# A change to a kernel

A Trainium2 kernel in raw Bass for eight cores. Each change is traced through the code before it is run; then its result is given, and at the end why.

## The inputs

From the reference program:

~~~python
kernel_name = 'mk_prb_d1_jaxref_2048_7d9f79'
def setup_inputs(seed: int = 0):
    np.random.seed(seed)
    _w = jnp.asarray
    def _L0_attn_setup():
        import jax, jax.numpy as jnp
        import numpy as np
        C = 8.0
        B, S, D = (4, 4096, 2048)
        key = jax.random.key(seed)
        k1, k2, k3, k4 = jax.random.split(key, 4)
        x = jax.random.normal(k1, (B, S, D), dtype=jnp.float32)
        std = 1.0 / np.sqrt(D)
        Wa = jax.random.normal(k2, (D, D), dtype=jnp.float32) * std
        Wx = jax.random.normal(k3, (D, D), dtype=jnp.float32) * std
        ba = jnp.zeros((D,), dtype=jnp.float32)
        bx = jnp.zeros((D,), dtype=jnp.float32)
        u = jax.random.uniform(k4, (D,), minval=0.9, maxval=0.999, dtype=jnp.float32)
        Lam = -jnp.log(u ** (-1.0 / C) - 1.0)
        return {'x': x, 'Wa': Wa, 'Wx': Wx, 'ba': ba, 'bx': bx, 'Lam': Lam}
    _L0_attn_in = _L0_attn_setup()
    def _L0_ffn_setup():
        import jax, jax.numpy as jnp
        import numpy as np
        RANK = 64
        SCALING = 1.0 / RANK
        TEMPERATURE = 1.0
        key = jax.random.key(seed)
        k_x, k_a, k_b, k_w = jax.random.split(key, 4)
        B_, S, D = (4, 2048, 2048)
        E, R, O = (8, RANK, 2048)
        x = jax.random.normal(k_x, (B_, S, D), dtype=jnp.float32)
        A = jax.random.normal(k_a, (E, R, D), dtype=jnp.float32) * (1.0 / np.sqrt(D))
        Bw = jax.random.normal(k_b, (E, O, R), dtype=jnp.float32) * 0.02
        Wr = jax.random.normal(k_w, (E, D), dtype=jnp.float32) * (1.0 / np.sqrt(D))
        br = jnp.zeros((E,), dtype=jnp.float32)
        return {'x': x, 'A': A, 'B': Bw, 'Wr': Wr, 'br': br}
    _L0_ffn_in = _L0_ffn_setup()
    _d = {
        "L0_attn_x": _L0_attn_in["x"],
        "L0_attn_Wa": _L0_attn_in["Wa"],
        "L0_attn_Wx": _L0_attn_in["Wx"],
        "L0_attn_ba": _L0_attn_in["ba"],
        "L0_attn_bx": _L0_attn_in["bx"],
        "L0_attn_Lam": _L0_attn_in["Lam"],
        "L0_ffn_A": _L0_ffn_in["A"],
        "L0_ffn_B": _L0_ffn_in["B"],
        "L0_ffn_Wr": _L0_ffn_in["Wr"],
        "L0_ffn_br": _L0_ffn_in["br"],
    }
    _x0 = _d["L0_attn_x"]
    _d["L0_attn_x"] = jax.random.normal(jax.random.fold_in(jax.random.key(seed), 1), (8, 2048, 2048), dtype=_x0.dtype)
    del _x0
    return _d
~~~

## The kernel

This version passes the check below. Parts that the changes do not touch are left out, as marked.

~~~python
import numpy as np
from contextlib import ExitStack
import concourse.bass as bass
import concourse.mybir as mybir
from concourse.bass_utils import run_bass_kernel_spmd
F32 = mybir.dt.float32
BF16 = mybir.dt.bfloat16
F16 = mybir.dt.float16
AF = mybir.ActivationFunctionType
ALU = mybir.AluOpType
AX = mybir.AxisListType.X
S = 2048
D = 2048
ER = 512
EPS = 1e-5
XS = 128.0
NC = 2
NR = 5
LA = 4
# ... lines 20 to 27 left out
class Queue:
    def __init__(self, sem):
        self.sem = sem
        self.items = []
        self.met = {}
    def need(self, toks):
        for t in toks:
            if t is None:
                continue
            if isinstance(t, list):
                self.need(t)
                continue
            sem, v = t
            if self.met.get(id(sem), 0) < v:
                self.met[id(sem)] = v
                self.items.append(("wait", sem.h, v))
    def op(self, name, *args, after=(), inc=True, **kw):
        self.need(after)
        if inc:
            tok = self.sem.bump(1)
            self.items.append(("op", name, args, kw, self.sem.h, 1))
            return tok
        self.items.append(("op", name, args, kw, None, 0))
        return None
    def dma(self, out, in_, sem, after=()):
        self.need(after)
        tok = sem.bump(16)
        self.items.append(("dma", out, in_, sem.h))
        return tok
# ... lines 57 to 61 left out
            "stt": lambda: e.scalar_tensor_tensor,
            "scan": lambda: e.tensor_tensor_scan,
            "copy": lambda: e.tensor_copy, "memset": lambda: e.memset,
# ... lines 65 to 70 left out
        for it in self.items:
# ... lines 72 to 79 left out
def build_nc():
    nc = bass.Bass("TRN2", target_bir_lowering=False)
    def din(name, shape, dt=F32):
        return nc.dram_tensor(name, shape, dt, kind="ExternalInput").ap()
    xin = din("x", [S, D])
    xT = din("xT", [D, S])
    wu = din("wu", [16, 4, 128, 1024])
    apk = din("apk", [D, ER])
    btu = din("btu", [16, 128, 512])
    wr_d = din("wr", [128, 128])
    ba_d = din("ba_t", [128, 16])
    bx_d = din("bx_t", [128, 16])
    lam_d = din("lam_t", [128, 16])
    brb_d = din("brb", [128, 32])
    id_d = din("ident", [128, 128])
# ... lines 95 to 100 stand in the diff
        return Sem(top.enter_context(nc.semaphore(name)))
    def sb(name, shape, dt=F32):
        return top.enter_context(nc.sbuf_tensor(name, shape, dt))
    ident = sb("identf", [128, 128])
    ones = sb("onesf", [128, 128])
    selr = sb("selrf", [128, 8])
    brb = sb("brbf", [128, 32])
    ba = sb("ba_s", [128, 16])
    bx = sb("bx_s", [128, 16])
    lam = sb("lam_s", [128, 16])
    cng = sb("cng", [128, 16])
    epsb = sb("epsb", [128, 1])
    wrhl = sb("wrhl", [128, 512], BF16)
# ... lines 114 to 121 stand in the diff
    g_pr = sb("g_pr", [128, 32])
    g_pm = sb("g_pm", [128, 32])
    g_c1 = sb("g_c1", [128, 32])
    g_c2 = sb("g_c2", [128, 32])
    g_g = sb("g_g", [128, 32])
    g_mx = sb("g_mx", [128, 4])
    g_sm = sb("g_sm", [128, 4])
    g_rc = sb("g_rc", [128, 4])
    g_tm = sb("g_tm", [128, 4])
    xh = [sb(f"xh{j}", [128, 4096], F16) for j in range(7)]
    xl = [sb(f"xl{j}", [128, 4096], F16) for j in range(7)]
# ... lines 133 to 139 stand in the diff
    PE = Queue(newsem("q_pe"))
    ACT = Queue(newsem("q_act"))
    DVE = Queue(newsem("q_dve"))
    POOL = Queue(newsem("q_pool"))
    SP = Queue(newsem("q_sp"))
    def xc(j, kt, lo=False):
        t = xl[j] if lo else xh[j]
        return t[:, kt * 512:kt * 512 + 512]
    def ks(kt):
        return slice(kt * 128, kt * 128 + 128)
    def tcols(c, tb):
        return slice(c * 1024 + tb * 512, c * 1024 + tb * 512 + 512)
    def half(t, j):
        return t[:, j * 512:j * 512 + 512]
    s_cst = newsem("s_cst")
# ... lines 155 to 160 stand in the diff
    s_stg = [newsem(f"s_stg{j}") for j in range(2)]
    x_ok = [[None] * 8 for _ in range(7)]
    x_free = [None] * 7
    row_free = [[None] * 8 for _ in range(7)]
# ... lines 165 to 171 stand in the diff
    for t, d in ((ident, id_d), (ones, on_d), (selr, sel_d), (brb, brb_d),
                 (ba, ba_d), (bx, bx_d), (lam, lam_d)):
        cst = ACT.dma(t[:], d, s_cst)
    wrf = ch[17]
    wr_ld = ACT.dma(wrf[:, 0:128], wr_d, s_ch[17])
    eps_ok = DVE.op("memset", epsb[:], EPS)
    e1 = ACT.op("activation", cng[:], lam[:], AF.Exp, scale=-1.0, after=[cst])
# ... lines 179 to 181 left out
    def wr_view(o):
        return bass.AP(wrhl, o, [[512, 128], [32, 16], [1, 8]])
    wr_src = bass.AP(wrf, 0, [[512, 128], [8, 16], [1, 8]])
    wr1 = ACT.op("activation", wr_view(0), wr_src, AF.Copy, after=[wr_ld, z])
    wr_ok = DVE.op("tensor_tensor", wr_view(8), wr_src, wr_view(0),
                   ALU.subtract, after=[wr_ld, wr1])
# ... lines 188 to 197 stand in the diff
            w.append(st_hist.get("aggr"))
        t = DVE.op("bn_stats", st6[:, 6 * j:6 * j + 6], buf, after=w)
        if j == 3:
            st_hist["aggr"] = DVE.op("bn_aggr", mv[c][:, 2 * i:2 * i + 2],
# ... lines 202 to 346 stand in the diff
        elif kt < 8:
            mh, ml, xt_ok = tmp_view(kt, False), tmp_view(kt, True), tmp_ok[kt]
        else:
            mh, ml, xt_ok = xc(6, kt - 8), xc(6, kt - 8, True), x_ok[6][kt - 8]
        h_mov.append((kt, mh, ml))
        for e in range(4):
            for i, (w, m) in enumerate(((hi, mh), (hi, ml), (lo, mh))):
                p = PE.op("matmul", bank[HB[e]][:], w[:, ks(e)], m,
                          start=(n == 0 and i == 0), stop=(n == 15 and i == 2),
                          skip_group_check=True,
                          after=[a_ok[n], xt_ok,
                                 bank_free[HB[e]] if n == 0 else None],
                          inc=(i == 2 and (e == 3 or n == 15)))
# ... lines 360 to 365 stand in the diff
                    k, m0, m1 = h_mov[n - 3 + g]
                    r = PE.op("matmul", bank[RB][32 * g:32 * g + 32, :],
                              wrhl[:, k * 32:k * 32 + 32], m1 if i else m0,
                              start=(n == 3 and i == 0),
                              stop=(n == 15 and i == 1),
                              skip_group_check=True, tile_position=(0, 32 * g),
                              after=[wr1, wr_ok,
                                     bank_free[RB] if n == 3 else None],
                              inc=(i == 1 and g == 3))
# ... lines 375 to 388 left out
        bank_free[RB] = [lg]
# ... lines 390 to 405 left out
        bank_free[gb] = [t]
# ... lines 407 to 437 left out
    def gated(c, tb, e, buf, free, h_ok, p, gb):
        i = e % 2
        hf = buf["H"][e]
        t = DVE.op("tensor_tensor", hf, hf, bank[gb][:], ALU.mult,
                   after=[h_ok[e], p])
        bank_free[gb] = [t]
# ... lines 444 to 450 stand in the diff
                    after=[h, q])
        free["SG"][i] = [s]
        hg_ok[c, e, tb] = s
        return [h, q, s]
    UNITS = 16
    ITEMS = [(0, "P1"), (0, "P2")]
    for u in range(UNITS):
# ... lines 458 to 463 left out
        ITEMS += [(u, "H2")] if y else []
        if u + 1 < UNITS:
            ITEMS.append((u + 1, "P1"))
        ITEMS += [(u, "H3")] if y else []
        ITEMS += [(u, "P3"), (u, "P4")]
        if u + 1 < UNITS:
            ITEMS.append((u + 1, "P2"))
# ... lines 471 to 477 stand in the diff
    def gate_phase(c, background):
        slot_n[0] = 0
        roles = {0: {"A11": 4, "A12": 5, "A21": 0, "A22": 1, "S1": 2, "S2": 3}}
        for u in range(UNITS):
            p = roles[u]
            roles[u + 1] = {"A11": p["S1"], "A12": p["A11"], "A21": p["A21"],
                            "A22": p["S2"], "S1": p["A12"], "S2": p["A22"]}
        ld, made, idle, split_tok, slot, prod, post = {}, {}, {}, {}, {}, {}, {}
        hg_ld = {}
        def load(u, name, free):
            blk = ("A11", "A12", "A21", "A22").index(name)
            r = roles[u][name]
            ld[u, name] = SP.dma(wf[r][:], wu[u, blk], s_wf[r],
                                 after=[free, wf_free[r]])
            wf_free[r] = []
        def combine(q):
            if q >= NP:
                return
            u, name = ITEMS[q]
            r = roles[u]
            if name == "P6":
                t = DVE.op("tensor_tensor", wf[r["S1"]][:], wf[r["A21"]][:],
                           wf[r["A22"]][:], ALU.add,
                           after=[ld[u, "A21"], ld[u, "A22"],
                                  idle.get((u, "S1")), wf_free[r["S1"]]])
                made[u, "S1"] = t
                made[u, "S2"] = DVE.op("tensor_tensor", wf[r["S2"]][:],
                                       wf[r["S1"]][:], wf[r["A11"]][:],
                                       ALU.subtract,
                                       after=[t, ld[u, "A11"],
                                              idle.get((u, "S2")),
                                              wf_free[r["S2"]]])
                wf_free[r["S1"]] = wf_free[r["S2"]] = []
            if name == "P7":
                made[u, "S3"] = DVE.op("tensor_tensor", wf[r["A21"]][:],
                                       wf[r["A11"]][:], wf[r["A21"]][:],
                                       ALU.subtract, after=[made[u, "S1"]])
            if name == "P3":
                made[u, "S4"] = DVE.op("tensor_tensor", wf[r["A12"]][:],
                                       wf[r["A12"]][:], wf[r["S2"]][:],
                                       ALU.subtract,
                                       after=[made[u, "S2"], split_tok[u, "P2"]])
        def prep(q):
# ... lines 521 to 533 left out
            src, ok = {"P1": ("A11", "A11"), "P2": ("A12", "A12"),
                       "P6": ("S2", "S2"), "P5": ("S1", "S1"),
                       "P7": ("A21", "S3"), "P3": ("A12", "S4"),
                       "P4": ("A22", "A22")}[name]
            tok = ld[u, ok] if ok[0] == "A" else made[u, ok]
# ... lines 539 to 545 stand in the diff
            if n >= UNITS:
                if name == "P4":
                    for x in range(6):
                        wf_free[x] = [h, p, made[u, "S4"]] + split_tok[u, "P3"]
                return
            if name == "P5":
# ... lines 552 to 560 left out
        def product(q):
            u, name = ITEMS[q]
            s = slot[q]
            hi, lo = ring[s][:, 0:1024], ring[s][:, 1024:2048]
            if name[0] == "H":
                kb = int(name[1])
                for o in range(2):
# ... lines 568 to 570 left out
                    for tb in range(2):
                        b = YBK[2 * o + tb]
                        mh, ml = half(hi, tb), half(lo, tb)
                        for i, (wt, m) in enumerate(((bh, mh), (bh, ml), (bl, mh))):
                            p = PE.op("matmul", bank[b][:], wt, m,
                                      start=(kb == 0 and i == 0),
                                      stop=(kb == 3 and i == 2),
                                      skip_group_check=True,
# ... lines 579 to 673 left out
        def finish(hp, blk):
# ... lines 675 to 680 left out
            outs.append((hp, blk, o))
        def stores():
            for hp, blk, o in outs:
                ht = hp + 8 * (blk // 2)
                r = RTB[blk]
                ch_free[r] = [SP.dma(out[ks(ht), tcols(c, blk % 2)], ch[r][:],
# ... lines 687 to 703 stand in the diff
            hp, isx = u // 2, u % 2
            h1, h2 = hp, hp + 8
            if name == "P1":
                copy_out(u, "P1", S1B)
            elif name == "P6":
                copy_out(u, "P6", S2B)
            elif name == "P7":
                copy_out(u, "P7", S1B)
            if not isx:
                if name == "P2":
                    t = add_out(u, "P2", S1B, AB[0])
                    a_t[0] = sig(AB[0], ch[AB[0]][:], ba, h1, t)
                    if hp > 0:
                        scan(hp - 1, 2)
# ... lines 718 to 740 stand in the diff
                    a_t[2] = t
                    for blk, ht in ((0, h1), (3, h2), (1, h1), (2, h2)):
                        a_t[blk] = ACT.op("activation", ch[AB[blk]][:],
# ... lines 744 to 749 stand in the diff
                for blk in range(4):
                    s_t[blk] = ACT.op("activation", ch[SB[blk]][:],
                                      ch[AB[blk]][:], AF.Square,
                                      after=[a_t[blk], ch_free[SB[blk]]])
                    ch_free[SB[blk]] = []
                i_t[0] = i_add
            elif name == "P6":
                for blk in range(4):
# ... lines 758 to 761 left out
                    s_t[blk] = ACT.op("activation", ch[SB[blk]][:],
                                      ch[SB[blk]][:], AF.Sqrt, scale=-1.0,
                                      bias=1.0, after=[s_t[blk]])
# ... lines 765 to 799 left out
        done = [0]
        def step(q):
            combine(q + LA + 1)
            product(q)
            prep(q + LA)
            after_product(q)
            background(q)
            done[0] = q + 1
# ... lines 808 to 1033 stand in the diff
    for b in range(4):
# ... lines 1035 to 1040 stand in the diff
            SP.run(sync)
        @blk.tensor
        def _(tensor):
            PE.run(tensor)
        @blk.scalar
        def _(scalar):
            ACT.run(scalar)
        @blk.vector
        def _(vector):
            DVE.run(vector)
        @blk.gpsimd
        def _(gpsimd):
# ... lines 1053 to 1055 left out
def _prep_shared(inputs):
# ... lines 1057 to 1059 left out
    A = np.asarray(inputs["L0_ffn_A"], f32)
# ... lines 1061 to 1100 left out
~~~

## The check

Each version is built for the chip and then run in the instruction-level simulator with its race detector on. The run must end, and the outputs must be finite and agree with the reference within bounds. A version can fail by a data race, a semaphore race, a deadlock, NaN or inf, wrong values, a read of memory that it has not written, or a refusal by the build. The simulator fills memory that was never written with NaN and refuses most reads of bytes that still belong to an earlier tile.

## Change 1, to the kernel above

~~~diff
--- before.py
+++ after.py
@@ -95,6 +95,8 @@
     on_d = din("ones", [128, 128])
     sel_d = din("selr", [128, 8])
     out = nc.dram_tensor("out", [D, S], F32, kind="ExternalOutput").ap()
+    ad = nc.dram_tensor("ad", [16, 128, 1024], BF16, kind="Internal").ap()
+    xnd = nc.dram_tensor("xnd", [D, 1024], F32, kind="Internal").ap()
     hgd = nc.dram_tensor("hgd", [2, 4, 128, 2048], BF16, kind="Internal").ap()
     top = ExitStack()
     def newsem(name):
@@ -114,8 +116,10 @@
     car = sb("car", [128, 16])
     st6 = sb("st6", [128, 24])
     mv = [sb(f"mv{c}", [128, 16]) for c in range(NC)]
-    sd = sb("sd", [128, 4])
-    rs = sb("rs", [128, 4])
+    sd = sb("sd", [128, 8])
+    rs = sb("rs", [128, 8])
+    rsx = sb("rsx", [128, 8])
+    nbx = sb("nbx", [128, 8])
     g_lt = sb("g_lt", [128, 32])
     g_ls = sb("g_ls", [128, 32])
     g_ex = sb("g_ex", [128, 32])
@@ -133,7 +137,7 @@
     ring = [sb(f"ring{j}", [128, 2048], BF16) for j in range(NR)]
     btb = sb("btb", [128, 2048], BF16)
     wf = [sb(f"wf{j}", [128, 1024]) for j in range(6)]
-    ch = [sb(f"ch{j}", [128, 512]) for j in range(18)]
+    ch = [sb(f"ch{j}", [128, 512]) for j in range(19)]
     aux = [sb(f"aux{j}", [128, 512]) for j in range(2)]
     bank = [top.enter_context(nc.psum_tensor(f"pb{j}", [128, 512], F32))
             for j in range(8)]
@@ -155,6 +159,9 @@
     s_wf = [newsem(f"s_wf{j}") for j in range(6)]
     s_wh = [newsem(f"s_wh{j}") for j in range(12)]
     s_ch = [newsem(f"s_ch{j}") for j in range(18)]
+    s_ar = [newsem(f"s_ar{j}") for j in range(16)]
+    s_ad = [newsem(f"s_ad{j}") for j in range(4)]
+    s_nd = [newsem(f"s_nd{j}") for j in range(2)]
     s_out = [newsem(f"s_out{j}") for j in range(4)]
     s_rg = [newsem(f"s_rg{j}") for j in range(NR)]
     s_aux = [newsem(f"s_aux{j}") for j in range(2)]
@@ -165,7 +172,7 @@
     hg_ok = {}
     wf_free = [[] for _ in range(6)]
     ring_free = [[] for _ in range(NR)]
-    ch_free = [[] for _ in range(18)]
+    ch_free = [[] for _ in range(19)]
     aux_free = [[], []]
     bank_free = [[] for _ in range(8)]
     btb_free = []
@@ -188,10 +195,6 @@
     ch_free[17] = [wr_ok]
     sq0 = ACT.op("activation", sd[:, 0:1], epsb[:], AF.Sqrt, after=[eps_ok])
     st_hist = {}
-    def stat_load(c, i, j, buf, sem, free):
-        row = c * 1024 + i * 128
-        return SP.dma(buf, xin[row:row + 128, j * 512:j * 512 + 512], sem,
-                      after=[free])
     def stat_sum(c, i, j, buf, ld):
         w = [ld]
         if j == 0:
@@ -202,145 +205,186 @@
                                      st6[:], after=[t])
             st_hist[(c, i)] = st_hist["aggr"]
         return t
-    BM, BR = 0, 2
-    def bcast_tile(c, tb, i, dgm, dgr, free):
-        k = 8 * tb + 2 * i
-        t = ACT.op("activation", sd[:, i:i + 1], mv[c][:, k + 1:k + 2], AF.Sqrt,
-                   bias=epsb[:], after=[st_hist[(c, 4 * tb + i)], sq0,
-                                        st_hist.get("dg")])
-        m = DVE.op("tensor_scalar", dgm[:, ks(i)], ident[:], mv[c][:, k:k + 1],
-                   None, ALU.mult, after=[cst, free, st_hist[(c, 4 * tb + i)]])
-        r = DVE.op("reciprocal", rs[:, i:i + 1], sd[:, i:i + 1], after=[t])
-        r = DVE.op("tensor_scalar", dgr[:, ks(i)], ident[:], rs[:, i:i + 1], XS,
-                   ALU.mult, ALU.mult, after=[r])
-        if i == 3:
-            st_hist["dg"] = r
-        PE.op("matmul", bank[BM][:, ks(i)], ones[:], dgm[:, ks(i)], start=True,
-              stop=True, skip_group_check=True, after=[cst, m, bank_free[BM]],
-              inc=False)
-        return PE.op("matmul", bank[BR][:, ks(i)], ones[:], dgr[:, ks(i)],
-                     start=True, stop=True, skip_group_check=True,
-                     after=[r, bank_free[BR]])
-    def bcast_end(p):
-        m = DVE.op("copy", aux[0][:], bank[BM][:], after=[p, aux_free[0]])
-        r = ACT.op("activation", aux[1][:], bank[BR][:], AF.Copy,
-                   after=[p, aux_free[1]])
-        bank_free[BM], bank_free[BR] = [m], [r]
+    BCM, BCR = ch[7], ch[18]
+    def bcast_diag(c, tb, free):
+        w = [st_hist[(c, 4 * tb + 3)], st_hist.get("dg"), cst, free]
+        var = bass.AP(mv[c], 8 * tb + 1, [[16, 128], [2, 4]])
+        t = ACT.op("activation", sd[:, 0:4], var, AF.Sqrt, bias=epsb[:], after=w)
+        r = DVE.op("reciprocal", rs[:, 0:4], sd[:, 0:4], after=[t])
+        for i in range(4):
+            k = 8 * tb + 2 * i
+            DVE.op("tensor_scalar", BCM[:, ks(i)], ident[:], mv[c][:, k:k + 1],
+                   None, ALU.mult, after=w)
+            r = DVE.op("tensor_scalar", BCR[:, ks(i)], ident[:], rs[:, i:i + 1],
+                       XS, ALU.mult, ALU.mult, after=[r])
+        st_hist["dg"] = r
+        return r
+    def bcast(dg):
+        for b, d in ((4, BCM), (5, BCR)):
+            for i in range(4):
+                p = PE.op("matmul", bank[b][:, ks(i)], ones[:], d[:, ks(i)],
+                          start=True, stop=True, skip_group_check=True,
+                          after=[cst, dg, bank_free[b]], inc=(i == 3))
+        m = DVE.op("copy", BCM[:], bank[4][:], after=[p])
+        r = ACT.op("activation", BCR[:], bank[5][:], AF.Copy, after=[p])
+        bank_free[4], bank_free[5] = [m], [r]
         return [m, r]
     wh = [half(wf[j // 2], j % 2) for j in range(12)]
-    CX = (13, 14, 15, 16, 17)
-    XB = {j: wh[j] for j in range(8)}
-    XB.update({12 + j: ch[b][:] for j, b in enumerate(CX)})
-    xb_sem = {j: s_wh[j] for j in range(8)}
-    xb_sem.update({12 + j: s_ch[b] for j, b in enumerate(CX)})
-    POOLS = [list(range(8)), list(range(8)) + [12, 13, 14, 15, 16],
-             [12, 13, 14, 15, 16, 4, 5, 6, 7]]
-    xb_free = {j: [] for j in XB}
-    xb_idle = list(XB)
-    def xb_next(pool):
-        b = next(j for j in xb_idle if j in POOLS[pool])
-        xb_idle.remove(b)
+    XB = wh[:8]
+    xb_free = {j: [] for j in range(8)}
+    xb_idle = list(range(8))
+    def xb_next():
+        b = xb_idle.pop(0)
         return b, XB[b]
     def xb_give(b, toks):
         xb_free[b] = list(toks)
         xb_idle.append(b)
-    def split(src, ready, j, kt, extra=()):
-        w = [ready, x_free[j], row_free[j][kt], list(extra)]
+    def split(src, ready, j, kt):
+        w = [ready, x_free[j], row_free[j][kt]]
         t = ACT.op("activation", xc(j, kt), src, AF.Copy, after=w)
-        p = POOL.op("tensor_tensor", xc(j, kt, True), src, xc(j, kt),
-                    ALU.subtract, after=w + [t])
+        p = DVE.op("tensor_tensor", xc(j, kt, True), src, xc(j, kt),
+                   ALU.subtract, after=w + [t])
         x_ok[j][kt] = [t, p]
         return [t, p]
-    def x_load(pool, c, tb, kt):
-        b, v = xb_next(pool)
-        ld = SP.dma(v, xT[ks(kt), tcols(c, tb)], xb_sem[b], after=[xb_free[b]])
-        return b, v, ld
-    def x_norm(v, ld, bc):
-        t = DVE.op("tensor_tensor", v, v, aux[0][:], ALU.subtract, after=[ld, bc])
-        return DVE.op("tensor_tensor", v, v, aux[1][:], ALU.mult, after=[t])
-    x1_ld = {}
-    def x_first_load(c, n):
-        x1_ld[n] = x_load(0, c, 0, KORD[n])
-    def x_first(c, n, bc):
-        kt = KORD[n]
-        b, v, ld = x1_ld[n]
-        t = x_norm(v, ld, bc)
-        xb_give(b, split(v, t, 0 if kt < 8 else 4, kt % 8))
-        aux_free[0] = aux_free[1] = [t]
     TMP = (3, 4, 5, 6, 7, 8, 9, 10)
     tmp_ok = [None] * 8
     chx = [t[:].bitcast(F16) for t in ch]
     def tmp_view(kt, lo):
         return half(chx[TMP[kt]], 1 if lo else 0)
-    held = {}
-    x2_ld = {}
-    def x_second_load(c, kt):
-        pool = 1 if kt < 6 else 2
-        x2_ld[kt] = (x_load(pool, c, 1, kt), x_load(pool, c, 1, kt + 8))
-    def x_second(c, kt, bc):
-        pool = 1 if kt < 6 else 2
-        (b1, B12, l1), (b2, B22, l2) = x2_ld[kt]
-        n1 = x_norm(B12, l1, bc)
-        n2 = x_norm(B22, l2, bc)
-        aux_free[0] = aux_free[1] = [n2]
+    def combos(kt, B12, n1, B22, n2):
         w = [n1, ch_free[TMP[kt]]]
         t = ACT.op("activation", tmp_view(kt, False), B12, AF.Copy, after=w)
-        p12 = POOL.op("tensor_tensor", tmp_view(kt, True), B12,
-                      tmp_view(kt, False), ALU.subtract, after=w + [t])
-        tmp_ok[kt] = [t, p12]
+        d12 = DVE.op("tensor_tensor", tmp_view(kt, True), B12,
+                     tmp_view(kt, False), ALU.subtract, after=w + [t])
+        tmp_ok[kt] = [t, d12]
         s22 = split(B22, n2, 6, kt)
-        b3, T1 = xb_next(pool)
+        b3, T1 = xb_next()
         q = DVE.op("tensor_tensor", T1, B12, xc(0, kt), ALU.subtract,
                    after=[n1, xb_free[b3], x_ok[0][kt]])
         q = DVE.op("tensor_tensor", T1, T1, xc(0, kt, True), ALU.subtract, after=[q])
-        sT1 = split(T1, q, 5, kt)
-        b4, T3 = xb_next(pool)
+        b4, T3 = xb_next()
         q3 = DVE.op("tensor_tensor", T3, B22, B12, ALU.subtract,
                     after=[n1, n2, xb_free[b4]])
-        xb_give(b1, [t, p12, q3])
-        b5, T2 = xb_next(pool)
+        sT1 = split(T1, q, 5, kt)
+        b5, T2 = xb_next()
         q2 = DVE.op("tensor_tensor", T2, B22, T1, ALU.subtract,
                     after=[n2, q, xb_free[b5]])
-        b6, X3 = xb_next(pool)
+        xb_give(b4, split(T3, q3, 2, kt))
+        xb_give(b3, sT1 + [q2])
+        b6, X3 = xb_next()
         q4 = DVE.op("tensor_tensor", X3, xc(4, kt), T2, ALU.subtract,
                     after=[q2, xb_free[b6], x_ok[4][kt]])
         q5 = DVE.op("tensor_tensor", X3, X3, xc(4, kt, True), ALU.add, after=[q4])
+        xb_give(b5, split(T2, q2, 1, kt) + [q4])
         xb_give(b6, split(X3, q5, 3, kt))
-        xb_give(b2, s22 + [q2])
-        xb_give(b3, sT1 + [q2])
-        held[kt] = (b4, T3, q3, b5, T2, q2, q4)
-    def x_third(kt):
-        b4, T3, q3, b5, T2, q2, q4 = held[kt]
-        xb_give(b5, split(T2, q2, 1, kt, [a_done[2 * kt]]) + [q4])
-        xb_give(b4, split(T3, q3, 2, kt, [a_done[2 * kt + 1]]))
+        return [t, d12, q3], s22 + [q2, q3]
+    XN = {0: (2, 5), 1: (1, 3)}
+    land_free = [[] for _ in range(6)]
+    land = {}
+    xn_ok = {}
+    tr_done = {}
+    def xn_tile(tb, i, hf):
+        t = (xh if i < 2 else xl)[XN[tb][hf]]
+        return bass.AP(t, 0, [[4096, 128], [1, 4096]]).bitcast(F32).rearrange(
+            "p (k c) -> p k c", k=8)[:, :, (i % 2) * 128:(i % 2) * 128 + 128]
+    def land_load(p):
+        f = p % 6
+        row = (p // 2) * 128
+        land[p] = SP.dma(wf[f][:], xin[row:row + 128,
+                                       (p % 2) * 1024:(p % 2) * 1024 + 1024],
+                         s_wf[f], after=[land_free[f]])
+    def norm_tile(i):
+        for j in range(4):
+            p = 2 * i + j // 2
+            a = stat_sum(0, i, j, half(wf[p % 6], j % 2), land[p])
+        a = st_hist[(0, i)]
+        t = ACT.op("activation", sd[:, i:i + 1], mv[0][:, 2 * i + 1:2 * i + 2],
+                   AF.Sqrt, bias=epsb[:], after=[a, sq0])
+        r = DVE.op("reciprocal", rs[:, i:i + 1], sd[:, i:i + 1], after=[t])
+        r = DVE.op("tensor_scalar", rsx[:, i:i + 1], rs[:, i:i + 1], XS, None,
+                   ALU.mult, after=[r])
+        r = DVE.op("stt", nbx[:, i:i + 1], mv[0][:, 2 * i:2 * i + 1], -1.0,
+                   rsx[:, i:i + 1], ALU.mult, ALU.mult, after=[r])
+        for h in range(2):
+            p = 2 * i + h
+            t = ACT.op("activation", xn_tile(i // 4, i % 4, h),
+                       wf[p % 6][:].rearrange("p (k c) -> p k c", k=8),
+                       AF.Identity, scale=rsx[:, i:i + 1], bias=nbx[:, i:i + 1],
+                       after=[r])
+            land_free[p % 6] = [t]
+        xn_ok[i // 4, i % 4] = t
+    def transposed(tb, kt, b):
+        for i in range(4):
+            p = PE.op("matmul", bank[b][:, ks(i)],
+                      xn_tile(tb, i, kt // 8)[:, kt % 8, :], ident[:],
+                      start=True, stop=True, skip_group_check=True,
+                      after=[cst, xn_ok[tb, i], bank_free[b]], inc=(i == 3))
+        row_free[XN[tb][kt // 8]][kt % 8] = p
+        return p
+    def x_first0(n):
+        kt = KORD[n]
+        b = n % 3
+        p = transposed(0, kt, b)
+        bank_free[b] = split(bank[b][:], p, 0 if kt < 8 else 4, kt % 8)
+    def x_second0(kt):
+        p1 = transposed(1, kt, 0)
+        p2 = transposed(1, kt + 8, 2)
+        b, B12 = xb_next()
+        t = ACT.op("activation", B12, bank[0][:], AF.Copy, after=[p1, xb_free[b]])
+        bank_free[0] = [t]
+        f1, f2 = combos(kt, B12, t, bank[2][:], p2)
+        xb_give(b, f1)
+        bank_free[2] = f2
+    nd_ok = {}
+    x1_ld, x2_ld = {}, {}
+    def xn_load(tb, kt):
+        b, v = xb_next()
+        ld = SP.dma(v, xnd[ks(kt), tb * 512:tb * 512 + 512], s_wh[b],
+                    after=[xb_free[b], nd_ok[tb, kt]])
+        return b, v, ld
+    def x_first1(n):
+        kt = KORD[n]
+        b, v, ld = x1_ld[n]
+        xb_give(b, split(v, ld, 0 if kt < 8 else 4, kt % 8))
+    def x_second1_load(kt):
+        x2_ld[kt] = (xn_load(1, kt), xn_load(1, kt + 8))
+    def x_second1(kt):
+        (b1, B12, l1), (b2, B22, l2) = x2_ld[kt]
+        f1, f2 = combos(kt, B12, l1, B22, l2)
+        xb_give(b1, f1)
+        xb_give(b2, f2)
     KORD = [k for i in range(8) for k in (i, i + 8)]
     HB = (4, 5, 6, 7)
     RB = 3
     AST = (0, 1, 2)
-    a_ld, a_ok, a_done = {}, {}, {}
-    def a_view(n, lo):
-        t = xl[1 + n % 2] if lo else xh[1 + n % 2]
-        r = n // 2
-        return t[:].bitcast(BF16)[:, r * 512:r * 512 + 512]
+    rg = [half(r[:].bitcast(F32), j) for r in ring for j in range(2)]
+    btf = btb[:].bitcast(F32)
+    AR = [x.bitcast(BF16) for x in
+          rg[0:4] + wh[8:12] + [half(btf, 0), half(btf, 1)] + rg[4:10]]
+    a_ld, a_ok, a_done, ad_ok = {}, {}, {}, {}
+    ar_free = [[] for _ in range(16)]
     def a_load(n):
         f = AST[n % 3]
         kt = KORD[n]
         a_ld[n] = SP.dma(ch[f][:], apk[ks(kt), :], s_ch[f], after=[ch_free[f]])
     def a_row(n):
         f = AST[n % 3]
-        w = [a_ld[n], x_free[1 + n % 2]]
-        t = ACT.op("activation", a_view(n, False), ch[f][:], AF.Copy, after=w)
-        p = POOL.op("tensor_tensor", a_view(n, True), ch[f][:],
-                    a_view(n, False), ALU.subtract, after=w + [t])
+        hi, lo = half(AR[n], 0), half(AR[n], 1)
+        w = [a_ld[n], ar_free[n]]
+        t = ACT.op("activation", hi, ch[f][:], AF.Copy, after=w)
+        p = DVE.op("tensor_tensor", lo, ch[f][:], hi, ALU.subtract, after=w + [t])
         ch_free[f] = [t, p]
         a_ok[n] = [t, p]
+        ad_ok[n] = POOL.dma(ad[n], AR[n], s_ad[n % 4], after=[t, p])
+    def a_again(n):
+        a_ok[n] = [SP.dma(AR[n], ad[n], s_ar[n], after=[ad_ok[n], ar_free[n]])]
     h_mov = []
     h_done = {}
     def h_step(c, tb, n):
         kt = KORD[n]
         if n == 0:
             h_mov.clear()
-        hi, lo = a_view(n, False), a_view(n, True)
+        hi, lo = half(AR[n], 0), half(AR[n], 1)
         if tb == 0:
             j = 0 if kt < 8 else 4
             mh, ml, xt_ok = xc(j, kt % 8), xc(j, kt % 8, True), x_ok[j][kt % 8]
@@ -360,6 +404,7 @@
                 if n == 15 and i == 2:
                     h_done[e] = p
         a_done[n] = p
+        ar_free[n] = [p] + ([ad_ok[n]] if c == 0 else [])
         if n % 4 == 3:
             for i in range(2):
                 for g in range(4):
@@ -444,7 +489,7 @@
         sg = buf["SG"][i]
         hi, lo = half(sg, 0), half(sg, 1)
         h = ACT.op("activation", hi, hf, AF.Copy, after=[t, free["SG"][i]])
-        q = POOL.op("tensor_tensor", lo, hf, hi, ALU.subtract,
+        q = DVE.op("tensor_tensor", lo, hf, hi, ALU.subtract,
                     after=[t, h, free["SG"][i]])
         o = hgd[c, e].rearrange("p (w t n) -> p w t n", w=2, t=2)[:, :, tb, :]
         s = ACT.dma(o, sg.rearrange("p (w n) -> p w n", w=2), s_stg[i],
@@ -471,7 +516,7 @@
     NP = len(ITEMS)
     B_, C_ = 2, 3
     S1B, S2B = 0, 1
-    AB, IB, SB, XSB, RTB = (2, 3, 4, 5), (6, 6, 7, 8), (9, 10, 11, 12), 13, (14, 15, 16, 17)
+    AB, IB, SB, XSB, RTB = (2, 3, 4, 5), (6, 6, 13, 8), (9, 10, 11, 12), 13, (14, 15, 16, 17)
     YBK = (4, 5, 6, 7)
     slot_n = [0]
     car_ok = {}
@@ -539,7 +584,7 @@
             hi, lo = ring[s][:, 0:1024], ring[s][:, 1024:2048]
             w = [tok, ring_free[s]]
             h = ACT.op("activation", hi, wf[r[src]][:], AF.Copy, after=w)
-            p = POOL.op("tensor_tensor", lo, wf[r[src]][:], hi, ALU.subtract,
+            p = DVE.op("tensor_tensor", lo, wf[r[src]][:], hi, ALU.subtract,
                         after=w + [h])
             split_tok[u, name] = [h, p]
             n = u + 1
@@ -687,17 +732,17 @@
                                      s_out[blk], after=[o])]
             outs.clear()
         def bt_load(hp, o):
-            ch_t = SP.dma(aux[o][:], btu[hp + 8 * o], s_aux[o], after=[aux_free[o]])
-            bt_ld[o] = ch_t
+            bt_ld[o] = SP.dma(ch[XSB][:], btu[hp + 8 * o], s_ch[XSB],
+                              after=[ch_free[XSB]])
         bt_ld = {}
         def bt_split(hp, o):
             hi = btb[:, o * 1024:o * 1024 + 512]
             lo = btb[:, o * 1024 + 512:o * 1024 + 1024]
             w = [bt_ld[o], btb_free]
-            h = ACT.op("activation", hi, aux[o][:], AF.Copy, after=w)
-            p = POOL.op("tensor_tensor", lo, aux[o][:], hi, ALU.subtract,
-                        after=w + [h])
-            aux_free[o] = [h, p]
+            h = ACT.op("activation", hi, ch[XSB][:], AF.Copy, after=w)
+            p = DVE.op("tensor_tensor", lo, ch[XSB][:], hi, ALU.subtract,
+                       after=w + [h])
+            ch_free[XSB] = [h, p]
             bt_ok[hp] = bt_ok.get(hp, []) + [h, p]
         def after_product(q):
             u, name = ITEMS[q]
@@ -718,23 +763,24 @@
                         finish(hp - 1, 0)
                         finish(hp - 1, 1)
                 elif name == "P6":
-                    bt_load(hp, 0)
-                    bt_load(hp, 1)
                     if hp > 0:
                         scan(hp - 1, 3)
                         finish(hp - 1, 2)
+                        bt_load(hp, 0)
                 elif name == "P5":
-                    bt_split(hp, 0)
                     if hp > 0:
                         finish(hp - 1, 3)
+                    else:
+                        bt_load(hp, 0)
                 elif name == "P7":
                     t = add_out(u, "P7", S1B, AB[3])
                     a_t[3] = sig(AB[3], ch[AB[3]][:], ba, h2, t)
                     stores()
+                    bt_split(hp, 0)
+                    bt_load(hp, 1)
                 elif name == "P3":
                     t = add_out(u, "P3", S2B, AB[1])
                     a_t[1] = sig(AB[1], ch[AB[1]][:], ba, h1, t)
-                    bt_split(hp, 1)
                 elif name == "P4":
                     t = sig(AB[2], bank[u % 2][:], ba, h2, prod[u, "P4"])
                     bank_free[u % 2] = [t]
@@ -744,6 +790,7 @@
                                           ch[AB[blk]][:], AF.Exp,
                                           scale=cng[:, ht:ht + 1],
                                           after=[a_t[blk], cng_ok])
+                    bt_split(hp, 1)
                 return
             if name == "P2":
                 i_add = add_out(u, "P2", S1B, IB[0])
@@ -808,226 +855,228 @@
         def begin():
             load(0, "A11", None)
             load(0, "A12", None)
-        def rest_of_phase():
-            load(0, "A21", None)
-            load(0, "A22", None)
-            combine(2)
-            for q in range(done[0], NP):
-                step(q)
         return begin, prep, product, after_product, load, combine, step
     def half_b(ap):
         return ap.bitcast(BF16)
-    rg = [half(r[:].bitcast(F32), j) for r in ring for j in range(2)]
-    def g_buf1():
-        w = rg[4:10] + [ch[11][:], ch[12][:]]
-        f = [ring_free[2 + j // 2] for j in range(6)] + [ch_free[11], ch_free[12]]
+    def g_bufs(blocks, f):
+        w = [ch[j][:] for j in blocks]
         b = {"LG": w[0], "H": w[1:5], "GX": w[5], "SG": [half_b(w[6]), half_b(w[7])]}
         fr = {"LG": f[0], "H": f[1:5], "GX": f[5], "SG": [f[6], f[7]]}
         return b, fr
-    def g_buf2():
-        w = [ch[j][:] for j in (6, 7, 8, 9, 10, 11, 12, 13)]
-        hd = [h_done[e] for e in range(5)]
-        f = [ch_free[j] + hd for j in (6, 7, 8, 9, 10, 11, 12, 13)]
-        b = {"LG": w[0], "H": w[1:5], "GX": w[5], "SG": [half_b(w[6]), half_b(w[7])]}
-        fr = {"LG": f[0], "H": f[1:5], "GX": f[5], "SG": [f[6], f[7]]}
-        return b, fr
-    AH = 3
-    XH = 4
-    def bcast_all(c, tb, pool):
-        b0, dm = xb_next(pool)
-        b1, dr = xb_next(pool)
-        for i in range(4):
-            p = bcast_tile(c, tb, i, dm, dr, xb_free[b0] + xb_free[b1])
-        xb_give(b0, [p])
-        xb_give(b1, [p])
-        return bcast_end(p)
-    bc1, bc2 = [None], [None]
-    fed = {"xl": 0, "x": 0, "al": 0, "a": 0}
-    def feed_loads(c, xl_, al_):
-        while True:
-            xm = min(xl_, 16, fed["x"] + 6)
-            am = min(al_, 16, fed["a"] + 3)
-            if fed["xl"] < xm and (fed["xl"] <= fed["al"] or fed["al"] >= am):
-                x_first_load(c, fed["xl"])
-                fed["xl"] += 1
-            elif fed["al"] < am:
-                a_load(fed["al"])
-                fed["al"] += 1
-            else:
-                return
-    def feed(c, xl_, x_, al_, a_):
-        feed_loads(c, xl_, al_)
-        x_, a_ = min(x_, fed["xl"]), min(a_, fed["al"])
-        while fed["x"] < x_ or fed["a"] < a_:
-            if fed["x"] < x_ and (fed["x"] <= fed["a"] or fed["a"] >= a_):
-                x_first(c, fed["x"], bc1[0])
-                fed["x"] += 1
-            else:
-                a_row(fed["a"])
-                fed["a"] += 1
-        feed_loads(c, xl_, al_)
-    ST2 = (11, 12, 14, 15)
+    GB1 = (11, 12, 13, 14, 15, 16, 17, 2)
+    GB2 = (6, 7, 8, 9, 10, 11, 12, 13)
     def x_and_h(c, gp):
         begin, prep, product, after_product, load, combine, step = gp
-        if c == 0:
-            begin()
         for n in range(16):
             if c == 0:
-                b = ST2[n % 4]
-                ld = stat_load(0, 4 + n // 4, n % 4, ch[b][:], s_ch[b], ch_free[b])
-                feed(c, n + XH + 4, n + XH, n + AH + 3, n + AH)
-                ch_free[b] = [stat_sum(0, 4 + n // 4, n % 4, ch[b][:], ld)]
+                if n < 4:
+                    for p in (10 + 2 * n, 11 + 2 * n):
+                        if p < 16:
+                            land_load(p)
+                if n + 4 < 16:
+                    a_load(n + 4) if n + 4 >= 3 else None
+                if n < 4:
+                    norm_tile(4 + n)
+                if n == 1:
+                    for k in (4, 5, 6, 7):
+                        ar_free[k] = list(land_free[4 + (k - 4) // 2])
+                if n == 3:
+                    for j in range(8):
+                        xb_free[j] = list(land_free[j // 2])
+                if n + 2 < 16:
+                    x_first0(n + 2)
+                if n + 2 < 16:
+                    a_row(n + 2)
+                if n == 10:
+                    x_second0(0)
+                if n == 13:
+                    x_second0(1)
             else:
-                feed(c, n + 8 + 6, n + 8, n + AH + 3, n + AH)
-                if n == 8:
-                    bc2[0] = bcast_all(c, 1, 1)
-                if n in (9, 10):
-                    x_second_load(c, n - 9)
-                if n == 12:
-                    x_second(c, 0, bc2[0])
+                if n + 10 < 16:
+                    x1_ld[n + 10] = xn_load(0, KORD[n + 10])
+                if n + 6 < 16:
+                    x_first1(n + 6)
+                if n + 6 < 16:
+                    a_again(n + 6)
+                if n in (8, 11, 14):
+                    x_second1_load((n - 8) // 3)
+                if n in (10, 13):
+                    x_second1((n - 10) // 3)
             h_step(c, 0, n)
-        if c == 0:
-            for b in (14, 15):
-                xb_free[b - 1] = list(ch_free[b])
-            x_second_load(0, 0)
-            x_second_load(0, 1)
-            bc2[0] = bcast_all(c, 1, 1)
-            x_second(c, 0, bc2[0])
-        buf, free = g_buf1()
+        buf, free = g_bufs(GB1, [list(ch_free[j]) for j in GB1])
         lg, hok = h_out(buf, free)
         gts = None
         for n in range(16):
             kt = n // 2
-            if n % 2 == 0:
-                if kt > 0:
-                    x_third(kt - 1)
-                if kt + 2 < 8:
-                    x_second_load(c, kt + 2)
-                if kt + 1 < 8:
-                    x_second(c, kt + 1, bc2[0])
-                if kt == 7:
-                    for w in (0, 1):
-                        wf_free[w] = xb_free[2 * w] + xb_free[2 * w + 1]
-                    load(0, "A21", None)
-                    load(0, "A22", None)
+            if n % 2 == 0 and kt + 2 < 8:
+                if c == 0:
+                    x_second0(kt + 2)
+                else:
+                    x_second1(kt + 2)
+                    if kt + 3 < 8:
+                        x_second1_load(kt + 3)
+            if n == 12:
+                for w in range(4):
+                    wf_free[w] = xb_free[2 * w] + xb_free[2 * w + 1]
+                load(0, "A21", None)
+                load(0, "A22", None)
             h_step(c, 1, n)
+            if n == 8:
+                wf_free[4] = ar_free[4] + ar_free[5]
+                wf_free[5] = ar_free[6] + ar_free[7]
+                begin()
             if n == 3:
                 gts = gates(logits_t(buf, lg, 1), 1)
-            if n in (6, 8, 10, 12):
-                e = (n - 6) // 2
+            if n in (5, 7, 9, 11):
+                e = (n - 5) // 2
                 last = gated(c, 0, e, buf, free, hok,
                              gate_rows(e, gts, buf, free, 1), 1)
-            if n == 5:
-                prep(0)
-            if n == 9:
-                prep(1)
-            if n == 11:
-                product(0)
-                after_product(0)
-        x_third(7)
-        for w in (2, 3):
-            wf_free[w] = xb_free[2 * w] + xb_free[2 * w + 1]
-        for j, b in enumerate(CX):
-            ch_free[b] = ch_free[b] + xb_free[12 + j]
+            if n in (11, 13):
+                s = (n - 11) // 2
+                ring_free[s] = ar_free[2 * s] + ar_free[2 * s + 1]
+                prep(s)
+        for s in (2, 3, 4):
+            ring_free[s] = ar_free[6 + 2 * s] + ar_free[7 + 2 * s]
+        btb_free[:] = ar_free[8] + ar_free[9]
         al = last + free["SG"][0] + free["SG"][1] + free["GX"] + [gts]
-        for s in (2, 3, 4):
-            ring_free[s] = list(al)
-        ch_free[11] = ch_free[12] = list(al)
+        for j in GB1:
+            ch_free[j] = list(al)
         hd = [h_done[e] for e in range(5)]
         for b in TMP:
             ch_free[b] = ch_free[b] + hd
     def tail_gates(c):
-        buf, free = g_buf2()
+        buf, free = g_bufs(GB2, [list(ch_free[j]) for j in GB2])
         lg, hok = h_out(buf, free)
         st = {}
         def run(q):
-            if q == 1:
+            if q == 0:
                 st["g"] = gates(logits_t(buf, lg, 4), 4)
-            elif q in (2, 3, 4, 5):
-                e = q - 2
+            elif q in (1, 2, 3, 4):
+                e = q - 1
                 last = gated(c, 1, e, buf, free, hok,
                              gate_rows(e, st["g"], buf, free, 4), 4)
                 if e == 3:
                     al = last + free["SG"][0] + free["SG"][1] + free["GX"]
-                    for j in range(6, 14):
+                    for j in GB2:
                         ch_free[j] = list(al)
         return run
-    ST_LD = ("P2", "P6", "P5", "P7", "P3")
-    st_n = {"ld": 0, "sum": 0}
-    st_tok = {}
-    def later_stats(q):
-        u, name = ITEMS[q]
-        lds = u % 2 == 1 and name in ST_LD
-        sums = (u % 2 == 1 and name in ("P5", "P7", "P3", "P4")) or \
-            (u % 2 == 0 and u > 0 and name == "P2")
-        if sums and st_n["sum"] < st_n["ld"]:
-            n = st_n["sum"]
-            b = n % 2
-            aux_free[b] = [stat_sum(1, n // 4, n % 4, aux[b][:], st_tok[n])]
-            st_n["sum"] += 1
-        if lds and st_n["ld"] < 32:
-            n = st_n["ld"]
-            b = n % 2
-            st_tok[n] = stat_load(1, n // 4, n % 4, aux[b][:], s_aux[b], aux_free[b])
-            st_n["ld"] += 1
+    todo = [("st", n) for n in range(32)]
+    norms = {tb: [(tb, kt) for kt in KORD] for tb in range(2)}
+    loaded = []
+    aux_at = [0, 0]
+    bc = {"tb": 0, "stage": 0, "tok": None, "last": []}
+    def later_tokens(t, wa):
+        while loaded and loaded[0][2] <= t - 2:
+            task, b, _, ld = loaded.pop(0)
+            if task[0] == "st":
+                n = task[1]
+                aux_free[b] = [stat_sum(1, n // 4, n % 4, aux[b][:], ld)]
+                aux_at[b] = t
+            else:
+                _, tb, kt = task
+                v = aux[b][:]
+                q = DVE.op("tensor_tensor", v, v, BCM[:], ALU.subtract,
+                           after=[ld, bc["tok"]])
+                q = DVE.op("tensor_tensor", v, v, BCR[:], ALU.mult, after=[q])
+                bc["last"] = [q]
+                nd_ok[tb, kt] = POOL.dma(xnd[ks(kt), tb * 512:tb * 512 + 512], v,
+                                         s_nd[b], after=[q])
+                aux_free[b] = [nd_ok[tb, kt]]
+                aux_at[b] = t + 2
+        tb = bc["tb"]
+        if bc["stage"] == 1:
+            bc["tok"] = bcast(bc["dg"])
+            bc["stage"] = 2
+        elif bc["stage"] == 0 and tb < 2 and wa and (1, 4 * tb + 3) in st_hist:
+            bc["dg"] = bcast_diag(1, tb, bc["last"] + ch_free[7])
+            bc["stage"] = 1
+        elif bc["stage"] == 2 and not norms[tb] and \
+                not any(x[0][0] == "nm" for x in loaded):
+            bc["tb"], bc["stage"] = tb + 1, 0
+        for b in range(2):
+            if aux_at[b] > t or any(x[1] == b for x in loaded):
+                continue
+            tb = bc["tb"]
+            if bc["stage"] == 2 and norms[tb]:
+                _, kt = norms[tb].pop(0)
+                ld = SP.dma(aux[b][:], xT[ks(kt), tcols(1, tb)], s_aux[b],
+                            after=[aux_free[b]])
+                loaded.append((("nm", tb, kt), b, t, ld))
+            elif todo:
+                task = todo.pop(0)
+                n = task[1]
+                row = 1024 + (n // 4) * 128
+                ld = SP.dma(aux[b][:], xin[row:row + 128,
+                                           (n % 4) * 512:(n % 4) * 512 + 512],
+                            s_aux[b], after=[aux_free[b]])
+                loaded.append((task, b, t, ld))
     tails = {}
+    bgt = [0]
     def bg0(q):
         tails[0](q)
-        later_stats(q)
         u, name = ITEMS[q]
+        if q >= 6 and not (bc["tb"] == 2):
+            later_tokens(bgt[0], u % 2 == 0 and name != "P1")
+            bgt[0] += 1
         if u == UNITS - 1:
             if name == "P7":
                 for j in range(8):
                     xb_free[j] = list(wf_free[j // 2])
-                bc1[0] = bcast_all(1, 0, 0)
-                for k in fed:
-                    fed[k] = 0
-                feed(1, 6, 0, 0, 0)
+                for n in range(8):
+                    x1_ld[n] = xn_load(0, KORD[n])
             if name == "H2":
-                feed(1, 6, 1, 0, 0)
+                x_first1(0)
             if name == "H3":
-                feed(1, 8, 3, 0, 0)
+                for s in (0, 1):
+                    ar_free[2 * s] = ar_free[2 * s + 1] = list(ring_free[s])
+                for n in (4, 5, 6, 7):
+                    ar_free[n] = list(wf_free[4 + (n - 4) // 2])
+                ar_free[8] = ar_free[9] = list(btb_free)
+                for n in range(4):
+                    a_again(n)
+                x_first1(1)
             if name == "P3":
-                feed(1, 11, 5, 3, 1)
+                for n in (2, 3, 4):
+                    x_first1(n)
+                for n in (8, 9):
+                    x1_ld[n] = xn_load(0, KORD[n])
+                for n in (4, 5):
+                    a_again(n)
+            if name == "P4":
+                x_first1(5)
+                for s in (2, 3, 4):
+                    ar_free[6 + 2 * s] = ar_free[7 + 2 * s] = list(ring_free[s])
     def bg1(q):
         tails[1](q)
-    for n in range(16):
-        b = n % 12
-        ld = stat_load(0, n // 4, n % 4, wh[b], s_wh[b],
-                       st_hist.get(("wh", b)))
-        st_hist["ld", n] = ld
-        if n >= 4:
-            m = n - 4
-            st_hist["wh", m % 12] = stat_sum(0, m // 4, m % 4, wh[m % 12],
-                                             st_hist["ld", m])
-    for m in range(12, 16):
-        st_hist["wh", m % 12] = stat_sum(0, m // 4, m % 4, wh[m % 12],
-                                         st_hist["ld", m])
-    for b in range(8):
-        xb_free[b] = [st_hist["wh", b]]
-    for w in (4, 5):
-        wf_free[w] = [st_hist["wh", 2 * w], st_hist["wh", 2 * w + 1]]
-    feed(0, 3, 0, 2, 0)
+    def go_on(gp):
+        begin, prep, product, after_product, load, combine, step = gp
+        combine(2)
+        for q in range(2, LA):
+            combine(q + 1)
+            prep(q)
+        combine(LA)
+        for q in range(NP):
+            step(q)
+    for p in range(6):
+        land_load(p)
+    for n in range(3):
+        a_load(n)
     for i in range(4):
-        p = bcast_tile(0, 0, i, ch[16][:], ch[17][:], ch_free[17])
-    xb_free[15] = xb_free[16] = [p]
-    bc1[0] = bcast_end(p)
+        norm_tile(i)
+        for p in (6 + 2 * i, 7 + 2 * i):
+            if p < 10:
+                land_load(p)
+    a_row(0)
+    x_first0(0)
+    a_load(3)
+    x_first0(1)
+    a_row(1)
     gp0 = gate_phase(0, bg0)
     x_and_h(0, gp0)
     tails[0] = tail_gates(0)
-    def go_on(gp):
-        begin, prep, product, after_product, load, combine, step = gp
-        combine(2)
-        for q in range(2, LA + 1):
-            combine(q + 1)
-            prep(q)
-        for q in range(1, NP):
-            step(q)
     go_on(gp0)
-    for j, b in enumerate(CX):
-        xb_free[12 + j] = list(ch_free[b])
+    xb_idle.sort()
     gp1 = gate_phase(1, bg1)
-    gp1[0]()
     x_and_h(1, gp1)
     tails[1] = tail_gates(1)
     go_on(gp1)
@@ -1035,6 +1084,10 @@
         SP.need([(s_out[b], s_out[b].n)])
     for i in range(2):
         SP.need([(s_stg[i], s_stg[i].n)])
+    for i in range(4):
+        POOL.need([(s_ad[i], s_ad[i].n)])
+    for i in range(2):
+        POOL.need([(s_nd[i], s_nd[i].n)])
     with nc.Block("all") as blk:
         @blk.sync
         def _(sync):
~~~

### Trace

1. Hunks in order.
 - DRAM scratch `ad` and `xnd`.
 - `sd`/`rs` widened to 8 columns; `rsx` and `nbx` added; `ch` grows to 19 blocks.
 - 22 semaphores added (`s_ar`, `s_ad`, `s_nd`); `ch_free` grows to 19.
 - `stat_load` removed.
 - `bcast_tile` replaced by `bcast_diag`/`bcast` on `ch[7]`, `ch[18]` and banks 4 and 5.
 - Half 0 normalises token rows into `xh`/`xl` (`xn_tile`) and transposes on PE through banks 0 to 2.
 - Half 1 reads `xnd`.
 - A rows live in `AR` (ring, `wh[8:12]`, `btb`) and spill to `ad`.
 - POOL subtracts move to DVE.
 - `IB[2]` moves from 7 to 13.
 - `bt_load`/`bt_split` move from `aux[o]` to `ch[XSB]`, which is `ch[13]`.
 - The gate buffers become `GB1`/`GB2`, the tail gates run one item earlier, the background becomes `later_tokens`, and final POOL waits are added.

2. Space. xh and xl take 14 × 8192 = 114688 bytes per partition. Ring takes 20480, btb 4096, wf 24576, `ch` 19 × 2048 = 38912, aux 4096, for 206848 in all. ident, ones and wrhl add 2048. The small tiles are a few hundred bytes of constants and statistics, plus about ten `g_*` tiles of 128 bytes, near 2.2 KB. The total is near 211100 bytes, against about 208 KiB = 212992 usable in the Trainium skill's SBUF page. It fits narrowly as printed.

3. Row-to-row transpose. `xn_tile` views a 4096-element F16 tile as 8 × 256 F32, so row k is bytes 1024k to 1024k+1023, the same bytes as `xc(j, k)`. Could `split` overwrite a row that PE still reads? `transposed` sets `row_free[XN[tb][kt // 8]][kt % 8] = p`, and `split` waits on `row_free[j][kt]`. For kt=0 at n=10, `x_first0(12)` is already issued, so tb 0 has kt 0 to 6 and 8 to 13 transposed. Rows 0 of tiles 2 and 5 are therefore read before `combos(0)`, and rows 0 of tiles 1 and 3 belong to the two `transposed(1, ..)` calls just made. The rows are closed by these tokens, PE matmuls completing in program order.

4. Operand legality. `matmul(bank[b][:, ks(i)], xn_tile[..], ident)` gives the tile's transpose in one bank. Each 128-column part uses start and stop, and `start` clears bits but not data, as the Trainium skill's PSUM page states, so four disjoint parts survive. The Identity activation takes a [P,1] scale `rsx` and bias `nbx`, giving (x − mean)·rs·128. The PSUM `bank` inputs appear only on ACT and DVE, and the subtracts that might read PSUM moved off POOL. Nothing here is refused.

5. `later_tokens`. With 7 products per unit plus the H items, NP is about 144. Statistics load at t = 0, 2, 4, ..., and n=15 is summed at t=16, which releases the tb 0 diagonal. Thirty-two normalisation tasks at roughly two per four calls take about 64 calls per tile set when loads alternate, less overlap; stats finish alongside. That is tight-looking but no missing `nd_ok` key is shown for the early loads. In `bcast`, banks 4 and 5 wait on `bank_free`, and `wa` excludes P1, which sits between H2 and H3. No fault is established here.

6. `ch[13]` has new users. The question: who holds `ch[13]` when the first `bt_load` is issued? `GB2 = (6, 7, 8, 9, 10, 11, 12, 13)` and `"SG": [half_b(w[6]), half_b(w[7])]` make SG[1] equal to `ch[13]`. `gated` uses `i = e % 2`, so e=1 and e=3 write and store from `ch[13]`. `tail_gates.run` issues e = q − 1 for q = 1 to 4: e=1 at q=2 and e=3 at q=4. Only after e=3 does it set `ch_free[j] = list(al)`.

7. Where `bt_load(0, 0)` falls. Under `elif name == "P5"`, with hp=0, the else branch runs `bt_load(hp, 0)`. `go_on` now steps from q=0. ITEMS starts with P1, P2 of unit 0 (q=0, 1). The left-out lines 458 to 463 must hold P6, P5 and P7 of unit 0, since the printed lines after them are H2, P1 of unit 1, H3, P3, P4 and P2. P5 of unit 0 is thus at q=2, 3 or 4, whichever order is used. `step` calls `after_product(q)` before `background(q)`, so this DMA is issued before the tail's `ch_free[13]` is set.

8. Does anything else order it? `bt_load` waits on `ch_free[XSB]`, which holds the `al` list from `GB1` in `x_and_h`. That list covers the tb 0 gates only. With the order P6, P5, P7 implied by the branch chain, at q=2 `gated` e=1 emits the ACT write of `hi`, the DVE write of `lo`, and `ACT.dma(o, sg..., s_stg[i])` with token s kept in `free["SG"][1]`. At q=3 SP issues `dma(ch[13], btu[0])`, waiting on none of h, q or s. The old home `aux[o]` had no such sharing, so the removed block carried no wait that could help.

9. The other end. At q=4, `bt_split(0, 0)` reads `ch[13]`, and `bt_load(0, 1)` then loads `ch[13]` after [h, p]. The same step's background issues e=3, whose ACT copy writes the `hi` half of `ch[13]` after only the multiply and `free["SG"][1]`, not the new load's token. If P5 stood at q=4 instead, the load would still precede e=3 unordered. Data for the B factors could also be destroyed: the later `bt_split(0, 1)` at P4 reads whichever writer landed last. A load and a staging store in DRAM/SBUF run on DMA engines that the Trainium skill's DMA page says nothing but a completion semaphore orders.

10. Other sharing, briefly. `IB[2]` = 13 is used in odd units, after `bt_split(hp, 1)` at P4 has set `ch_free[13]`; its wait inside `sig` is in left-out lines. `ch[7]` as BCM starts after q ≥ 6, with `ch_free[7]` already holding the tail's tokens, so that one is ordered.

11. Forecast. The unordered accesses to `ch[13]` between the first B-factor loads and SG[1] of the tail gates exist on every schedule in phase 0, long before outputs are compared. Wrong values would follow from the same overlap, but the race detector should report it first. The narrow space total and the unseen lines leave some doubt.

Verdict before the run: it fails with a data race (chance of passing: 8 in 100).

### Result

The version failed with a semaphore race.

~~~text
SemaphoreRace: SP (I-108) waits for semaphore $158 s_ad0 >= 32, which can be met by Pool (I-14202) (incremented it to 16), Pool (I-14214) (incremented it to 32) and also by Pool (I-14226) (incremented it to 48), Pool (I-14238) (incremented it to 64): on hardware the wait may pass after either.
~~~

## Trying a fix

SP wants `s_ad0 >= 32`. Pool I-14202 and I-14214 are the counted increments (16, 32); I-14226 and I-14238 (48, 64) are uncounted. `s_ad[n % 4]` puts rows 0, 4, 8, 12 on `s_ad0`, and their `POOL.dma` calls wait only for `t, p`. SP reaches 32 through `ad_ok[4]` in `ar_free[4]`, passed to `wf_free[4]` before `begin()`; `a_again` repeats it. Each spill gets its own semaphore: waits between spills would serialise them. `s_nd` needs nothing: each later store follows a reload that waited for the earlier one.

Steps 6 to 9 hold on a second fault: `GB2` stages SG[1] in `ch[13]`, where `bt_load` lands. `ch[14]` has the same `GB1` tokens and no printed user in unit 0, so SG[1] moves there.

~~~diff
--- before.py
+++ after.py
@@ -161,5 +161,5 @@
     s_ch = [newsem(f"s_ch{j}") for j in range(18)]
     s_ar = [newsem(f"s_ar{j}") for j in range(16)]
-    s_ad = [newsem(f"s_ad{j}") for j in range(4)]
+    s_ad = [newsem(f"s_ad{j}") for j in range(16)]
     s_nd = [newsem(f"s_nd{j}") for j in range(2)]
     s_out = [newsem(f"s_out{j}") for j in range(4)]
@@ -376,5 +376,5 @@
         ch_free[f] = [t, p]
         a_ok[n] = [t, p]
-        ad_ok[n] = POOL.dma(ad[n], AR[n], s_ad[n % 4], after=[t, p])
+        ad_ok[n] = POOL.dma(ad[n], AR[n], s_ad[n], after=[t, p])
     def a_again(n):
         a_ok[n] = [SP.dma(AR[n], ad[n], s_ar[n], after=[ad_ok[n], ar_free[n]])]
@@ -865,5 +865,5 @@
         return b, fr
     GB1 = (11, 12, 13, 14, 15, 16, 17, 2)
-    GB2 = (6, 7, 8, 9, 10, 11, 12, 13)
+    GB2 = (6, 7, 8, 9, 10, 11, 12, 14)
     def x_and_h(c, gp):
         begin, prep, product, after_product, load, combine, step = gp
@@ -1085,5 +1085,5 @@
     for i in range(2):
         SP.need([(s_stg[i], s_stg[i].n)])
-    for i in range(4):
+    for i in range(16):
         POOL.need([(s_ad[i], s_ad[i].n)])
     for i in range(2):
~~~

Each `s_ad` semaphore now receives one increment of 16, so no later spill can meet a wait. Twelve semaphores are added, and the printed ones stay below the 256 on the core, of which some are reserved; SBUF does not grow. SG[1] in `ch[14]` is released at q = 4, likely before any RTB use, and `ch[13]` then belongs to `bt_load`. The main risk is `IB[2]` sharing `ch[13]` with `XSB`, whose users stand partly in left-out lines. Chance of passing: 62 in 100.

The patched version failed with a data race.

~~~text
RaceCondition: Single-core race (core 0)
READ(wf0) without proper synchronization with prior op WRITE(wf0) which is DVE instruction #236, but this READ is only synchronized with DVE instructions through #234.
Prior Instruction I-11506 : DVE TensorTensor out=[dt.float32@wf0_set:[[1024, 128], [1, 1024]]] in=[dt.float32@wf4_set:[[1024, 128], [1, 1024]], dt.float32@wf0_set:[[1024, 128], [1, 1024]]] op=AluOpType.subtract  update:S[q_dve]++1
Current Instruction I-11511 : DVE TensorTensor out=[dt.float32@wf0_set:[[1024, 128], [1, 1024]]] in=[dt.float32@wf4_set:[[1024, 128], [1, 1024]], dt.float32@wf0_set:[[1024, 128], [1, 1024]]] op=AluOpType.subtract  update:S[q_dve]++1
~~~

### A second try, on top of the first

The semaphore race is gone, and this run does not report `ch[13]`; a duplicate subtraction that the first fault hid now shows. I-11506 and I-11511 are the same DVE op, `wf0 = wf4 - wf0`. I-11511 reads what DVE #236 wrote but is synchronised only through #234.

It is `combine` for P7: A11 is `wf[4]`, A21 is `wf[0]`, and P7 is likely item 4, `LA`. With `LA = 4`, `go_on` loops over q = 2, 3, calling `combine(3)` and `combine(4)`; the added `combine(LA)` after the loop calls `combine(4)` again. `step(0)` starts at `combine(5)`.

A wait would leave the wrong value `A11 - (A11 - A21)`. The op must be emitted once, so the duplicate call goes.

~~~diff
--- before.py
+++ after.py
@@ -1055,5 +1055,4 @@
             combine(q + 1)
             prep(q)
-        combine(LA)
         for q in range(NP):
             step(q)
~~~

`combine` now runs exactly once for every item from 2: 2, 3 and 4 before the steps, then 5 onwards as `q + LA + 1`. `prep` likewise runs 0 and 1 in `x_and_h`, 2 and 3 in `go_on`, then 4 onwards. S3 is therefore formed once, in both phases, with no new resource. What remains open is a later fault, chiefly `IB[2]` and `XSB` sharing `ch[13]` through left-out lines. Chance of passing: 66 in 100.

The patched version passed the check.

The run confirms the three repairs together: sixteen `s_ad` semaphores, SG[1] in `ch[14]`, one `combine(4)`; nothing was run on a chip. The patch cures both reported faults and gives up no part of the change. The `ch[14]` move was not tested alone, and its choice rests partly on left-out lines. "`a_again` repeats it" is false for row 4: `met` already holds 32 there, so `a_again(4)` queues no wait on `s_ad[0]`.

## Why change 1 failed

The deciding rule is the one on the Trainium skill's DMA page: up to sixteen SDMA engines finish independently, so when two DMAs in flight share a semaphore, the later one's increments can fill the count that a wait expects from the earlier one. A DMA increment that a wait did not count is safe only when it is ordered after the wait or after the counted increments. The spills of rows 8 and 12 were ordered after neither.

A chip could be harmed: the wait may pass early and the weight load overwrite bytes of row 4 still being spilled. That corruption was not run. The earlier kernel had no spill of A rows and no `s_ad`.

The second reported fault follows another rule: for one item, an in-place update such as `wf0 = wf4 - wf0` may be emitted once only, because a repeat takes its own result as input. Before the change, `go_on` called `combine(q + 1)` in its loop and had no call after it, so no item was combined twice.

The trace in hindsight. Step 1 counted "22 semaphores added (`s_ar`, `s_ad`, `s_nd`)", yet no later step ran the rows through `s_ad[n % 4]`. Listing n = 0, 4, 8, 12 beside the tokens, and noting that `after=[t, p]` lacks the previous spill, would have shown the race.

Steps 6 to 9 found a separate, plausible hazard on `ch[13]`, between `bt_load` and the tail gates' SG[1]. The patched version moves that buffer, but no run reported the hazard. Step 11 and the verdict made it the reported fault, a data race. The report was a semaphore race, and the `begin()` wait is queued before `tail_gates(0)` is built.

Step 5 miscounted: each tile set has 16 normalisation tasks, about 32 calls at two per four; 64 covers both sets. Its "stats finish alongside" is false too: while `bc["stage"]` is 2 and `norms[tb]` has entries, `later_tokens` loads no statistics, so the remaining ones wait until the first set has been loaded.

Step 7 read `go_on` only for its start at q=0. Listing the arguments of `combine` with `LA = 4` gives 2, 3, 4 and then 4 again. The second run reported that repeat as a data race on `wf0`.

To carry over. When a change adds DMAs that share semaphores by a modulus, list each semaphore's tokens. For every wait below its final total, check that each later DMA on that semaphore is ordered after that wait, or after the completion of the DMAs that the wait counts. When a start-up loop's bounds change, list the arguments of every call that updates in place and check that each occurs once.
